# A change to a kernel

A Trainium2 kernel in raw Bass. Each change is traced through the code before it is run; then its result is given, and at the end why.

## The inputs

From the reference program:

~~~python
kernel_name = 'mk_decoder_preln_d2_seqx_r8_ee9d0e'
~~~

The reference program's inputs, by name, type and shape:

~~~text
x: float32 [2, 512, 128]
ctx_1024: float32 [2, 154, 128]
mask_BxSxS2_bk1: bool [2, 512, 154]
L0_attn_w_qkv: float32 [384, 128]
L0_attn_w_proj: float32 [128, 128]
L0_attn_q_norm_w: float32 [8]
L0_attn_k_norm_w: float32 [8]
L0_xattn_Wq: float32 [128, 1024]
L0_xattn_Wk: float32 [128, 1024]
L0_xattn_Wv: float32 [128, 1024]
L0_xattn_Wo: float32 [1024, 128]
L0_xattn_bo: float32 [128]
L0_ffn_ln1_w: float32 [128]
L0_ffn_c_attn_w: float32 [128, 384]
L0_ffn_c_proj_w: float32 [128, 128]
L0_ffn_ln2_w: float32 [128]
L0_ffn_router_w: float32 [128, 8]
L0_ffn_w1: float32 [128, 2048]
L0_ffn_w2: float32 [2048, 128]
L1_xattn_Wq: float32 [128, 128]
L1_xattn_bq: float32 [128]
L1_xattn_Wk: float32 [128, 128]
L1_xattn_bk: float32 [128]
L1_xattn_Wv: float32 [128, 128]
L1_xattn_bv: float32 [128]
L1_ffn_rw1: float32 [128, 128]
L1_ffn_rb1: float32 [128]
L1_ffn_rw2: float32 [128, 8]
L1_ffn_rb2: float32 [8]
L1_ffn_we1: float32 [8, 128, 512]
L1_ffn_be1: float32 [8, 512]
L1_ffn_we2: float32 [8, 512, 128]
L1_ffn_be2: float32 [8, 128]
~~~

## The kernel

This version passes the check below. Parts that the changes do not touch are left out, as marked.

~~~python
from contextlib import ExitStack
import concourse.bass as bass
from concourse import mybir
P = 128
NB = 2
NT = 4
TOK = NT * P
CTX = 154
REM = CTX - P
RP = 32
HC = CTX // 2
H = 16
HD = 8
# ... lines 14 to 17 left out
SLOT = 64
E = 8
# ... lines 20 to 26 left out
L1X_SCALE = P ** -0.5
ALU = mybir.AluOpType
ACT = mybir.ActivationFunctionType
FP = mybir.dt.float32
BF = mybir.dt.bfloat16
U8 = mybir.dt.uint8
AX = mybir.AxisListType.X
CHUNKS = [[(0, 0)], [(1, 0), (3, 384)], [(2, 0)]]
PT_AT = [0, TOK, 2 * TOK, TOK + 384]
C_ID, C_CAUSAL, C_CAUSALT, C_COS, C_SIN, C_TRI, C_END = 0, 128, 640, 768, 800, 832, 896
def decoder(nc, a, out):
    with ExitStack() as ctx:
        def sb(name, shape, dt=FP):
            return ctx.enter_context(nc.sbuf_tensor(name, shape, dt))
# ... lines 41 to 45 left out
        bank = [ctx.enter_context(nc.psum_tensor(f"bank{i}", [P, 512], FP)) for i in range(8)]
        con = sb("con", [P, C_END])
        ident = con[:, C_ID:C_ID + P]
# ... lines 49 to 60 left out
        ctxT = sb("ctxT", [P, NB * CTX])
        mask8 = sb("mask8", [P, NB * NT, CTX], U8)
        mask = sb("mask", [P, NB * NT, CTX])
        rows = sb("rows", [P, 4, P])
        bo, ln1_w, ln2_w, bv_row = (rows[:, i, :] for i in range(4))
        rb2 = sb("rb2", [P, E])
        cols = sb("cols", [P, 3 + E * F1])
        bq, bk, rb1, be1 = cols[:, 0:1], cols[:, 1:2], cols[:, 2:3], cols[:, 3:3 + E * F1]
        wq_l1 = sb("wq_l1", [P, 3, P])
# ... lines 70 to 82 left out
        zT = sb("zT", [P, NB, TOK])
# ... lines 84 to 99 left out
        slots = sb("slots", [P, 2, NT * H * SLOT], BF)
        qs, ks = (slots[:, i, :].rearrange("p (n c) -> p n c", c=SLOT) for i in range(2))
        v9 = sb("v9", [P, NT, H, 32])
        o_quad = sb("o_quad", [P, TOK])
        qkT = sb("qkT", [P, 3, 3 * TOK], BF)
        qmT = sb("qmT", [P, 2, TOK], BF)
        s_scr = sb("s_scr", [P, 2, TOK], BF)
        top = sb("top", [P, 2, NT, 2])
        pT = sb("pT", [P, 2, 2, 5 * TOK // 2])
        rsum = sb("rsum", [P, NT, 4])
        o_tok = sb("o_tok", [P, NT, P])
        oT = sb("oT", [P, TOK])
        kTx = sb("kTx", [P, NB, XC, CTX])
        wide = sb("wide", [P, 8, TOK])
        qTx = oxT = hT = wide
# ... lines 115 to 117 left out
        flat = pT[:].rearrange("p a h n -> p (a h n)")
        xpT = flat[:, 0:4 * TOK].rearrange("p (a h q) -> p a h q", a=2, h=2)
        xrT = flat[0:2 * RP, 4 * TOK:6 * TOK].rearrange("p (a q) -> p a q", a=2)
        xp = flat[:, 6 * TOK:6 * TOK + 8 * CTX].rearrange("p (a h k) -> p a h k", a=4, h=2)
        xq = o_quad[:, 0:8 * RP].rearrange("p (a h k) -> p a h k", a=4, h=2)
        xs = flat[:, 6 * TOK + 8 * CTX:6 * TOK + 12 * CTX].rearrange("p (a h k) -> p a h k", a=2, h=2)
        rT = sb("rT", [P, TOK])
        logit = sb("logit", [P, NT, E])
        g_max = sb("g_max", [P, NT])
        g_e = sb("g_e", [P, NT, E])
        g_cmp = sb("g_cmp", [P, NT * E, E])
        g_eq = sb("g_eq", [P, NT * E, E])
        g_rank = sb("g_rank", [P, NT * E])
# ... lines 131 to 155 stand in the diff
            ("x", x[:], a["x"].rearrange("b (t p) c -> p (b t) c", p=P)),
            ("con", con[:], a["con"]),
            ("att0", w_qkv[0][:], a["w_qkvT"]),
            ("qk_w", qk_w[:, 0, :], a["qn"].to_broadcast([P, HD])),
            ("qk_w", qk_w[:, 1, :], a["kn"].to_broadcast([P, HD])),
            ("ctx", ctxT[:], a["ctxT"]),
            ("wk_x", wk_x, a["xWk"]),
            ("wv_x", wv_x, a["xWv"]),
            ("l1kv", wq_l1[:], a["l1_wqkv"].rearrange("j p c -> p j c")),
            ("cols", cols[:], a["cols"]),
            ("rows", rows[:, 0, :], a["bo"].to_broadcast([P, P])),
            ("rows", rows[:, 1, :], a["ln1"].to_broadcast([P, P])),
            ("rows", rows[:, 2, :], a["ln2"].to_broadcast([P, P])),
            ("rows", rows[:, 3, :], a["bv"].to_broadcast([P, P])),
# ... lines 170 to 188 left out
        def loaded(eng, group):
            eng.wait_ge(sem(f"load_{group}"), group_size[group])
        x_stored = sem("x_stored")
        z_ready = sem("z_ready")
        x_added = sem("x_added")
# ... lines 194 to 200 left out
        def _(sp):
            for group, dst, src in loads:
                if group == "moe1":
                    sp.wait_ge(x_added, 4)
                sp.dma_start(dst, src).then_inc(sem(f"load_{group}"), 16)
            out_v = out.rearrange("b (t p) c -> p (b t) c", p=P)
            for b in range(NB):
                sp.wait_ge(x_added, 12 + b + 1)
                sp.dma_start(out_v[:, tiles(b), :], x[:, tiles(b), :]).then_inc(x_stored, 16)
            sp.wait_ge(x_stored, 16 * NB)
        @block.tensor
        def _(pe):
            mm, tr = nc.tensor.matmul, nc.tensor.transpose
            def context():
# ... lines 215 to 219 left out
                loaded(pe, "ctx")
                loaded(pe, "wk_x")
                for b in range(NB):
                    for c in range(XC):
                        o = start()
                        mm(o[:, 0:CTX], wk_x[:, c * P:c * P + P], ctxT[:, b * CTX:b * CTX + CTX],
# ... lines 226 to 254 left out
            def turn_z(s, b):
                pe.wait_ge(z_ready, 2 * s + b + 1)
# ... lines 257 to 259 left out
            def transpose_z(s, b):
                turn_z(s, b)
                pe.wait_ge(zT_ready, zt_index(s, b) + 1)
            def causal_attention(s, b):
# ... lines 264 to 267 left out
                if s == 2 or b == 1:
                    pe.wait_ge(x_added, 2 * s + b)
# ... lines 270 to 288 left out
                def turn_qm(u):
                    g = NP * b + u
                    pe.wait_ge(S("max_ready"), g + 1)
# ... lines 292 to 309 left out
                def scores(u, c):
                    g = NP * b + u
                    m = 6 * g + c
                    if m >= 3:
                        pe.wait_ge(S("pT_ready"), m - 2)
# ... lines 315 to 321 left out
                def values(u, j):
                    g = NP * b + u
                    if j == 0:
                        if u % 2 == 0 and g:
                            pe.wait_ge(S("o_done"), g // 2)
                        pe.wait_ge(S("pT_ready"), 6 * (g + 1))
# ... lines 328 to 332 left out
                    if j == NT - 1:
                        last.then_inc(S("o_full"), 1)
# ... lines 335 to 380 left out
            def cross_attention(b):
# ... lines 382 to 384 left out
                pe.wait_ge(x_added, 2 + b)
                for c in range(XC):
                    n = XC * b + c
                    if c >= 2:
                        pe.wait_ge(S("q_ready"), n - 1)
                    mm(bank[c % 2][:], wq_x[:, c * P:c * P + P], zT[:, b, :], start=True, stop=True)\
                        .then_inc(S("q_full"), 1)
                pe.wait_ge(S("q_ready"), XC * (b + 1))
                def scores(i):
# ... lines 394 to 401 left out
                    last.then_inc(S("s_full"), 1)
                def transposes(i):
# ... lines 404 to 406 left out
                    if g % 2 == 0 and g >= 4:
                        pe.wait_ge(S("pT_ready"), g // 2 - 1)
# ... lines 409 to 414 left out
                    if g % 2:
                        last.then_inc(S("pT_full"), 1)
                    last = tr(bank[6][0:2 * RP, t * P:t * P + P], xq[:, g % 4].rearrange("p h k -> p (h k)"), ident)
                    last.then_inc(S("rT_full"), 1)
                def values(c, part):
                    g = XC * b + c
                    if part == 0:
                        pe.wait_ge(S("pT_ready"), 2 * g + 2)
# ... lines 423 to 427 left out
                    else:
                        pe.wait_ge(S("rT_ready"), g + 1)
                        mm(bank[7][:], vr[:, b, c, :], xrT[:, g % 2, :], start=False, stop=True,
                           skip_group_check=True).then_inc(S("o_full"), 1)
# ... lines 432 to 448 left out
            def experts(s):
                n, fc = (0, F0) if s == 3 else (1, F1)
                S = lambda name: sem(f"m{s}_{name}")
                def router_input(b):
                    if s == 3:
                        return
                    mm(bank[0][:], rw1[:], zT[:, b, :], start=True, stop=True).then_inc(S("r_full"), 1)
                def logits(b):
# ... lines 457 to 460 left out
                    src, w = (zT[:, b, :], router) if s == 3 else (rT, rw2)
                    for t in range(NT):
                        last = mm(bank[1][:, t * E:t * E + E], src[:, t * P:t * P + P], w[:],
                                  start=True, stop=True)
                    last.then_inc(S("logit_full"), 1)
                def hidden(g):
                    b, e = divmod(g, E)
                    for c in range(fc):
# ... lines 469 to 472 left out
                        mm(bank[2 + m % 4][:], w1[n][:, f * P:f * P + P], zT[:, b, :],
                           start=True, stop=True).then_inc(S("h_full"), 1)
                def down(g):
# ... lines 476 to 479 left out
                    for t in range(NT):
                        for c in range(fc):
                            last = mm(bank[6 + g % 2][:, t * P:t * P + P],
# ... lines 483 to 485 left out
                def turn_gates(b):
                    pe.wait_ge(S("gate_ready"), b + 1)
                    for t in range(NT):
                        last = tr(bank[0][0:E, t * P:t * P + P], gate[:, b, t, :], ident)
                    last.then_inc(S("gT_full"), 1)
                def second_bias(b):
# ... lines 492 to 494 left out
                    else:
                        pe.wait_ge(x_added, 2 * s + b)
                    for t in range(NT):
                        last = mm(bank[1][:, t * P:t * P + P], gateT[:, t * P:t * P + P], be2[:],
                                  start=True, stop=True)
                    last.then_inc(S("be2_full"), 1)
                pe.wait_ge(x_added, 2 * s)
                transpose_z(s, 0)
                loaded(pe, "router" if s == 3 else "l1r")
                router_input(0)
                logits(0)
                loaded(pe, "moe0" if s == 3 else "moe1")
                for g in range(NB * E + 1):
# ... lines 508 to 510 left out
                        pe.wait_ge(zT_ready, zt_index(s, 1) + 1)
                        router_input(1)
                    if g:
                        down(g - 1)
                    if g == 0:
                        turn_z(s, 1)
                    if g == 1:
                        logits(1)
                    if s == 6 and g % E == BIAS_STEP and g < NB * E:
# ... lines 520 to 579 stand in the diff
            context()
            for b in range(NB):
                if b == 0:
                    pe.wait_ge(pre_done, PRE)
                causal_attention(0, b)
            for b in range(NB):
                cross_attention(b)
# ... lines 587 to 596 stand in the diff
            af = nc.scalar.activation
            own = sem("act_own")
            own_n = [0]
            def link(ins):
                own_n[0] += 1
                ins.then_inc(own, 1)
                act.wait_ge(own, own_n[0])
            norms = [0]
            def use_log_exp():
                nc.scalar.preload_act_table_set("natural_log_exp_and_others")
            def layer_norm():
                norms[0] += 1
                act.wait_ge(log_in, norms[0])
                link(af(ln_log[:], ln_var[:], ACT.Ln))
                af(ln_r0[:], ln_log[:], ACT.Exp, scale=-0.5).then_inc(log_out, 1)
            def copy_zT(s, b):
                act.wait_ge(zT_full, zt_index(s, b) + 1)
                nc.scalar.copy(zT[:, b, :], bank[0][:]).then_inc(zT_ready, 1)
            def context():
                i = 0
                for b in range(NB):
                    for c in range(XC):
                        i += 1
                        act.wait_ge(pre_full, i)
                        nc.scalar.copy(kTx[:, b, c, :], bank[(i - 1) % 4][:, 0:CTX]).then_inc(pre_done, 1)
                act.wait_ge(setup, 1)
                for b in range(NB):
                    for w in range(2):
                        i += 1
                        act.wait_ge(pre_full, i)
                        nc.scalar.copy(vx[:, b, 8 * w:8 * w + 8, :],
# ... lines 628 to 631 left out
                    for h in range(2):
                        r = slice(RP * h, RP * h + REM)
                        last = nc.scalar.copy(vr[r, b, :, XD * h:XD * h + XD],
                                              bank[(i - 1) % 4][r, :].rearrange("p (c d) -> p c d", d=XD))
                    last.then_inc(pre_done, 1)
                loaded(act, "cols")
                for b in range(NB):
                    i += 1
                    act.wait_ge(pre_full, i)
                    af(k1T[:, b, :], bank[(i - 1) % 4][:, 0:CTX], ACT.Identity, bias=bk).then_inc(pre_done, 1)
                    for h in range(2):
                        i += 1
                        act.wait_ge(pre_full, i)
                        nc.scalar.copy(v1[:, b, h, :], bank[(i - 1) % 4][0:HC, 0:P]).then_inc(pre_done, 1)
            def causal_attention(s, b):
                S = lambda name: sem(f"a{s}_{name}")
                copy_zT(s, b)
                for t in range(2):
# ... lines 650 to 652 left out
                    af(qk[:, 0, rows_t, :], src[:, 0], ACT.Copy, scale=1.0 if s == 0 else SELF_SCALE)
                    nc.scalar.copy(qk[:, 1, rows_t, :], src[:, 1])
                    nc.scalar.copy(v9[:, t, :, 0:HD], src[:, 2]).then_inc(S("qk_copied"), 1)
                if s == 0:
                    act.wait_ge(S("rms_in"), b + 1)
                    link(af(rms_l[:], rms_v[:], ACT.Ln))
                    af(rms_0[:], rms_l[:], ACT.Exp, scale=-0.5).then_inc(S("rms_out"), 1)
                act.wait_ge(S("qk_ready"), b + 1)
                n = NT * H
                def parts(i, dst, at, times):
                    src = (qk[:, i] if at == 0 else rest[:, i]).unsqueeze(2).to_broadcast([P, n, times, HD])
                    return nc.scalar.copy(dst[:, :, at:at + times * HD].rearrange("p n (r d) -> p n r d", r=times), src)
# ... lines 665 to 680 left out
                def copy_qmT(u):
                    g = NP * b + u
                    act.wait_ge(S("qm_full"), g + 1)
                    nc.scalar.copy(qmT[:, g % 2, :], bank[0][:].bitcast(BF)[:, 0:TOK]).then_inc(S("qm_turned"), 1)
# ... lines 685 to 688 left out
                for u in range(NP):
                    g = NP * b + u
                    if g >= 2:
                        act.wait_ge(S("o_full"), g - 1)
                    for c in range(6):
# ... lines 694 to 696 left out
                        af(pT[:, g % 2, c // 3, at:at + w], bank[4 + m % 3][:, 0:w], ACT.Exp)\
                            .then_inc(S("pT_ready"), 1)
# ... lines 699 to 703 left out
                nc.scalar.copy(oT[:, :], bank[0][:]).then_inc(S("oT_ready"), 1)
            def cross_attention(b):
                S = lambda name: sem(f"x_{name}")
                copy_zT(1, b)
                for c in range(XC):
                    act.wait_ge(S("q_full"), XC * b + c + 1)
                    nc.scalar.copy(qTx[:, c, :], bank[c % 2][:]).then_inc(S("q_ready"), 1)
                n = XC * NT
                def exps(i):
# ... lines 713 to 716 left out
                    for hh in range(2):
                        last = af(xp[:, g % 4, hh, 0:CTX], xs[:, g % 2, hh, :], ACT.Exp,
                                  bias=xneg[:, g % 2, hh:hh + 1], scale=-1.0,
                                  accum_out=xsum[:, g % 4, hh:hh + 1])
                    last.then_inc(S("p_ready"), 1)
                def copy_pT(k):
                    g = n // 2 * b + k
                    act.wait_ge(S("pT_full"), g + 1)
                    if g >= 4:
                        act.wait_ge(S("o_full"), g // 2 - 1)
                    at = g % 2 * 2 * P
                    nc.scalar.copy(xpT[:, g // 2 % 2, :, at:at + 2 * P].rearrange("p h (t q) -> p t h q", t=2),
                                   bank[4 + g % 2][:].rearrange("p (t h q) -> p t h q", t=2, h=2))\
                        .then_inc(S("pT_ready"), 1)
# ... lines 731 to 735 left out
            def experts(s):
                fc = F0 if s == 3 else F1
                S = lambda name: sem(f"m{s}_{name}")
                def router_input(b):
                    if s == 6:
                        act.wait_ge(S("r_full"), b + 1)
                        af(rT[:], bank[0][:], ACT.Silu, bias=rb1).then_inc(S("r_ready"), 1)
                def exp_logits(b):
                    act.wait_ge(S("gate_in"), b + 1)
                    af(g_e[:], logit[:], ACT.Exp).then_inc(S("gate_out"), 1)
                copy_zT(s, 0)
                router_input(0)
                exp_logits(0)
                for g in range(NB * E):
                    for c in range(fc):
# ... lines 751 to 755 left out
                        if s == 3:
                            ins = af(hT[:, m % 8, :], bank[2 + m % 4][:], ACT.Gelu)
                        else:
                            ins = af(hT[:, m % 8, :], bank[2 + m % 4][:], ACT.Silu, bias=be1[:, f:f + 1])
                        ins.then_inc(S("h_ready"), 1)
                    if g == 0:
                        copy_zT(s, 1)
                    if g == 1:
                        router_input(1)
                    if g == 2:
                        exp_logits(1)
                    if s == 6 and g % E == BIAS_STEP:
                        act.wait_ge(S("gT_full"), g // E + 1)
                        nc.scalar.copy(gateT[:], bank[0][0:E, :]).then_inc(S("gT_ready"), 1)
                    if s == 3 and g == E + 1:
                        use_log_exp()
                        layer_norm()
# ... lines 773 to 817 stand in the diff
            context()
            def batches(s, stage):
                for b in range(NB):
                    stage(b)
                    layer_norm()
                    if s == 1:
                        layer_norm()
            batches(0, lambda b: causal_attention(0, b))
# ... lines 826 to 833 stand in the diff
            for hh in range(2):
                other = slice(SLOT * (1 - hh), SLOT * (1 - hh) + SLOT)
                last = nc.gpsimd.memset(qkT[other, :, (1 + hh) * TOK:(2 + hh) * TOK], 0.0)
            last.then_inc(sem("zeroed"), 1)
            for g in range(NB * XC * NT):
                pool.wait_ge(sem("x_rs_ready"), g + 1)
                nc.gpsimd.tensor_tensor(xq[:, g % 4, :, 0:REM], xp[:, g % 4, :, P:CTX],
                                        xrs[:, g % 4, :].unsqueeze(2).to_broadcast([P, 2, REM]), ALU.mult)
                p = xp[:, g % 4, :, 0:P]
                nc.gpsimd.tensor_tensor(p, p, xrs[:, g % 4, :].unsqueeze(2).to_broadcast([P, 2, P]), ALU.mult)\
                    .then_inc(sem("x_p_normed"), 1)
        @block.vector
        def _(dve):
            v = nc.vector
            own = sem("dve_own")
            own_n = [0]
            def link(ins):
                own_n[0] += 1
                ins.then_inc(own, 1)
                dve.wait_ge(own, own_n[0])
            norms = [0]
            def inverse_root(r, r0, var, tmp):
                link(v.tensor_tensor(tmp, r0, r0, ALU.mult))
                link(v.tensor_tensor(tmp, tmp, var, ALU.mult))
                link(v.tensor_scalar(tmp, tmp, -0.5, 1.5, ALU.mult, ALU.add))
                link(v.tensor_tensor(r, r0, tmp, ALU.mult))
            def layer_norm(b, src, dst, weight=None, done=None):
                norms[0] += 1
                for t in range(NT):
                    ins = v.bn_stats(ln_stats[:, t, :], src[:, NT * b + t, :])
                link(ins)
                for t in range(NT):
                    ins = v.bn_aggr(ln_mv[:, t, :], ln_stats[:, t, :])
                link(ins)
                v.tensor_scalar(ln_var[:], ln_mv[:, :, 1], EPS_LN, None, ALU.add).then_inc(log_in, 1)
                dve.wait_ge(log_out, norms[0])
                dve.wait_ge(log_in, norms[0])
                inverse_root(ln_r[:], ln_r0[:], ln_var[:], ln_t[:])
                for t in range(NT):
                    ins = v.tensor_scalar(dst[:, NT * b + t, :], src[:, NT * b + t, :], ln_mv[:, t, 0:1],
                                          ln_r[:, t:t + 1], ALU.subtract, ALU.mult)
                if weight is not None:
                    link(ins)
                    d = dst[:, tiles(b), :]
                    ins = v.tensor_tensor(d, d, weight.unsqueeze(1).to_broadcast([P, NT, P]), ALU.mult)
                if done is None:
                    link(ins)
                else:
                    ins.then_inc(done, 1)
            def next_input(s, b):
                if s == 2:
                    loaded(dve, "rows")
                    layer_norm(b, x, y)
                    layer_norm(b, y, z, ln1_w, done=z_ready)
                elif s == 3:
                    layer_norm(b, y, z, ln2_w, done=z_ready)
                else:
                    layer_norm(b, x, z, done=z_ready)
            def make_constants():
                loaded(dve, "con")
                v.tensor_copy(ident_bf[:], ident)
# ... lines 895 to 901 left out
                loaded(dve, "qk_w")
# ... lines 903 to 912 left out
            def causal_attention(s, b):
                S = lambda name: sem(f"a{s}_{name}")
                for t in range(2, NT):
# ... lines 916 to 921 left out
                    ins = v.tensor_copy(v9[:, t, :, 0:HD], src[:, 2])
                ins.then_inc(S("v_ready"), 1)
# ... lines 924 to 962 left out
                def maximum(n_item):
# ... lines 964 to 978 left out
                    v.scalar_tensor_tensor(q_t[:, :, :, TERM * HD + 1], top[:, g % 2], -1.0,
                                           q_t[:, :, :, TERM * HD], ALU.mult, ALU.subtract)\
                        .then_inc(S("max_ready"), 1)
                def copy_quad(k):
                    dve.wait_ge(S("o_full"), NP * b + 2 * k + 2)
                    v.tensor_copy(o_quad[:], bank[7][:]).then_inc(S("quad_ready"), 1)
                def outputs(k):
# ... lines 986 to 989 left out
                    v.tensor_tensor(dst, o[:, :, :, 0:HD], rsum[:].unsqueeze(3).to_broadcast([P, NT, 4, HD]),
                                    ALU.mult).then_inc(S("o_done"), 1)
# ... lines 992 to 1007 left out
                v.tensor_tensor(dst[:, tiles(b), :], dst[:, tiles(b), :],
                                bank[7][:].rearrange("p (t c) -> p t c", t=NT), ALU.add).then_inc(x_added, 1)
                dve.wait_ge(x_added, 2 * s + b + 1)
            def cross_attention(b):
# ... lines 1012 to 1017 left out
                def maxima(i):
                    g = n * b + i
                    t = i % NT
                    dve.wait_ge(S("s_full"), g + 1)
                    if g >= 2:
                        dve.wait_ge(S("p_ready"), g - 1)
                    for hh in range(2):
                        ins = v.tensor_tensor_reduce(xs[:, g % 2, hh, :], bank[2 * (g % 2) + hh][:, 0:CTX],
                                                     mask[:, NT * b + t, :], -X_SCALE, -LOWEST, ALU.add,
                                                     ALU.min, xneg[:, g % 2, hh:hh + 1])
                    ins.then_inc(S("max_done"), 1)
                def invert(i):
                    g = n * b + i
                    dve.wait_ge(S("p_ready"), g + 1)
                    v.reciprocal(xrs[:, g % 4, :], xsum[:, g % 4, :]).then_inc(S("rs_ready"), 1)
                def copy_rT(c):
                    g = XC * b + c
                    dve.wait_ge(S("rT_full"), NT * (g + 1))
                    if g >= 2:
                        dve.wait_ge(S("o_full"), g - 1)
                    v.tensor_copy(xrT[:, g % 2, :], bank[6][0:2 * RP, :]).then_inc(S("rT_ready"), 1)
                def copy_oT(c):
                    g = XC * b + c
                    dve.wait_ge(S("o_full"), g + 1)
# ... lines 1042 to 1053 left out
                xb = x[:, tiles(b), :]
                loaded(dve, "rows")
                link(v.tensor_tensor(xb, xb, bo.unsqueeze(1).to_broadcast([P, NT, P]), ALU.add))
                dve.wait_ge(S("proj_full"), b + 1)
                v.tensor_tensor(xb, xb, bank[7][:].rearrange("p (t c) -> p t c", t=NT), ALU.add)\
                    .then_inc(x_added, 1)
                dve.wait_ge(x_added, 2 + b + 1)
            def gate_logits(s, b):
# ... lines 1062 to 1066 left out
                else:
                    loaded(dve, "l1r")
                    link(v.tensor_tensor(logit[:], src, rb2[:].unsqueeze(1).to_broadcast([P, NT, E]), ALU.add))
                link(v.tensor_reduce(g_max[:], logit[:], AX, ALU.max))
                v.tensor_tensor(logit[:], logit[:], g_max[:].unsqueeze(2).to_broadcast([P, NT, E]), ALU.subtract)\
                    .then_inc(S("gate_in"), 1)
            def gates(s, b):
# ... lines 1074 to 1076 left out
                if s == 3:
                    link(v.tensor_reduce(g_sum[:], g_e[:], AX, ALU.add))
                    link(v.reciprocal(g_sum[:], g_sum[:]))
                    link(v.tensor_tensor(g_e[:], g_e[:], g_sum[:].unsqueeze(2).to_broadcast([P, NT, E]), ALU.mult))
                by = g_e if s == 3 else logit
                for t in range(NT):
# ... lines 1083 to 1087 left out
                    ins = v.tensor_tensor(ge, ge, tri, ALU.mult)
                link(ins)
                link(v.tensor_tensor(g_cmp[:], g_cmp[:], g_eq[:], ALU.add))
                link(v.tensor_reduce(g_rank[:], g_cmp[:], AX, ALU.add))
                ge = g_e[:].rearrange("p t e -> p (t e)")
                link(v.scalar_tensor_tensor(ge, g_rank[:], 1.5, ge, ALU.is_lt, ALU.mult))
                link(v.tensor_reduce(g_sum[:], g_e[:], AX, ALU.add))
                link(v.reciprocal(g_sum[:], g_sum[:]))
                v.tensor_tensor(gate[:, b], g_e[:], g_sum[:].unsqueeze(2).to_broadcast([P, NT, E]), ALU.mult)\
                    .then_inc(S("gate_ready"), 1)
                dve.wait_ge(S("gate_ready"), b + 1)
            def experts(s):
# ... lines 1100 to 1104 left out
                for g in range(NB * E):
                    b, e = divmod(g, E)
                    dve.wait_ge(S("e_full"), g + 1)
                    for t in range(NT):
                        dst = total[:, NT * b + t, :]
                        ins = v.scalar_tensor_tensor(dst, bank[6 + g % 2][:, t * P:t * P + P], gate[:, b, t, e:e + 1],
                                                     dst, ALU.mult, ALU.add)
                    ins.then_inc(S("e_done"), 1)
                    dve.wait_ge(S("e_done"), g + 1)
                    if g == 1:
                        gates(s, 1)
                    if e < E - 1:
                        continue
                    tb, xb = total[:, tiles(b), :], x[:, tiles(b), :]
                    if s == 6:
                        dve.wait_ge(S("be2_full"), b + 1)
                        link(v.tensor_tensor(tb, tb, bank[1][:].rearrange("p (t c) -> p t c", t=NT), ALU.add))
                    v.tensor_tensor(xb, xb, tb, ALU.add).then_inc(x_added, 1)
# ... lines 1123 to 1183 stand in the diff
                    next_input(s + 1, b)
            batches(0, lambda b: causal_attention(0, b))
# ... lines 1186 to 1193 stand in the diff
VALUES_AFTER_ODD = ((), (), (0,), (1,), (2,), (3,))
BIAS_STEP = 4
def zt_index(s, b):
    return 2 * s + b - (2 if s > 4 else 0)
def kernel(**inputs):
    import numpy as np
    import concourse.bacc as bacc
    from concourse.bass_utils import run_bass_kernel_spmd
    def arr(name):
# ... lines 1203 to 1206 left out
    con[:, C_CAUSAL + TOK - P:C_CAUSAL + TOK] = np.where(r[None, :] <= r[:, None], 0.0, -3.0e38)
    con[:, C_CAUSALT:C_CAUSALT + P] = np.where(r[:, None] <= r[None, :], 0.0, -3.0e38)
    freqs = np.float32(32.0) ** (-np.arange(0, HD, 2, dtype=np.float32) / np.float32(HD))
    ang = np.arange(TOK, dtype=np.float32)[:, None] * freqs[None, :].astype(np.float32)
# ... lines 1211 to 1218 left out
    ins = {
        "x": arr("x"), "con": con, "w_qkvT": arr("L0_attn_w_qkv").T, "w_projT": arr("L0_attn_w_proj").T,
        "qn": arr("L0_attn_q_norm_w").reshape(1, HD), "kn": arr("L0_attn_k_norm_w").reshape(1, HD),
        "ctxT": arr("ctx_1024").reshape(NB * CTX, P).T, "xWq": arr("L0_xattn_Wq"), "xWk": arr("L0_xattn_Wk"),
# ... lines 1223 to 1234 left out
    for name, value in ins.items():
# ... lines 1236 to 1239 left out
    out = nc.dram_tensor("out_x", (NB, TOK, P), FP, kind="ExternalOutput").ap()
# ... lines 1241 to 1243 left out
~~~

## The check

Each version is built for the chip and then run in the instruction-level simulator with its race detector on. The run must end, and the outputs must be finite and agree with the reference within bounds. A version can fail by a data race, a semaphore race, a deadlock, NaN or inf, wrong values, a read of memory that it has not written, or a refusal by the build. The simulator fills memory that was never written with NaN and refuses most reads of bytes that still belong to an earlier tile. The race detector takes semaphore waits and drains, with what follows from them, as order. Queue order serves between TensorE's matmuls and transposes, except in the row-tile case below; on another engine it does not order a compute instruction's write after an earlier compute instruction's read, whatever the distance. It also counts as data races, when nothing orders them, two engines on one PSUM bank and 32-partition quadrant, reads included; two matmuls from different row tiles of one tiling mode into one bank and quadrant; and two Pool instructions in which different Q7 cores both read or both write the same 16 partitions, the cores being counted from each operand's start partition. A wait on an engine's compute instruction covers its earlier compute instructions. Most reads of SBUF or PSUM bytes last written under another tensor's name are refused, padding included.

## Change 1, to the kernel above

~~~diff
--- before.py
+++ after.py
@@ -131,25 +131,17 @@
         g_sum = sb("g_sum", [P, NT])
         gate = sb("gate", [P, NB, NT, E])
         gateT = sb("gateT", [E, TOK])
-        a_max = sb("a_max", [P, NT])
-        a_e = wide[:, 0, :].rearrange("p (t c) -> p t c", t=NT)
-        a_sum = sb("a_sum", [P, NT])
-        a_log = sb("a_log", [P, NT])
-        a_nb = sb("a_nb", [P, NT])
-        a_p = wide[:, 1, :].rearrange("p (t c) -> p t c", t=NT)
-        a_lp = wide[:, 2, :].rearrange("p (t c) -> p t c", t=NT)
-        a_scr = wide[:, 3, :].rearrange("p (t c) -> p t c", t=NT)
-        a_ent = sb("a_ent", [P, NT])
-        a_nent = sb("a_nent", [P, NT])
-        a_pT = wide[:, 4, :]
-        a_lpT = wide[:, 5, :]
-        b_p, b_pT = (slots[:, i, :].bitcast(FP).rearrange("p (t k) -> p t k", t=NT) for i in range(2))
-        b_sum = sb("b_sum", [P, NT])
-        b_rs = sb("b_rs", [P, NT])
+        a_max, a_sum, a_log, a_nb, a_ent, a_nent, b_sum, b_rs, c_max, c_neg = (
+            sb(name, [P, NB, NT]) for name in ("a_max", "a_sum", "a_log", "a_nb", "a_ent", "a_nent",
+                                               "b_sum", "b_rs", "c_max", "c_neg"))
+        a_p, a_lp = ([wide[:, 4 * b + i, :].rearrange("p (t c) -> p t c", t=NT) for b in range(NB)] for i in range(2))
+        a_pT, a_lpT = ([wide[:, 4 * b + i, :] for b in range(NB)] for i in (2, 3))
+        a_scr = [flat[:, (8 + b) * TOK:(9 + b) * TOK].rearrange("p (t c) -> p t c", t=NT) for b in range(NB)]
+        b_p, b_pT = ([slots[:, i, :].bitcast(FP).rearrange("p (t k) -> p t k", t=NT),
+                      flat[:, 4 * i * TOK:4 * (i + 1) * TOK].rearrange("p (t k) -> p t k", t=NT)] for i in range(2))
+        q1T = [oT[:], o_tok[:].rearrange("p t c -> p (t c)")]
         k1T = sb("k1T", [P, NB, CTX])
         v1 = sb("v1", [HC, NB, 2, P])
-        c_max = sb("c_max", [P, NT])
-        c_neg = sb("c_neg", [P, NT])
         def tiles(b):
             return slice(NT * b, NT * b + NT)
         loads = [
@@ -520,60 +512,71 @@
                         turn_gates(g // E)
                     if s == 6 and g % E == BIAS_STEP + 1 and g < NB * E:
                         second_bias(g // E)
-            def divergence_attention(b):
+            def divergence_attention():
                 S = lambda name: sem(f"d_{name}")
-                pe.wait_ge(x_added, 8 + b)
-                pe.wait_ge(S("p_ready"), NT * (b + 1))
-                for t in range(NT):
-                    last = tr(bank[0][:, t * P:t * P + P], a_p[:, t, :], ident)
-                last.then_inc(S("t_full"), 1)
-                pe.wait_ge(S("lp_ready"), NT * (b + 1))
-                for t in range(NT):
-                    last = tr(bank[1][:, t * P:t * P + P], a_lp[:, t, :], ident)
-                last.then_inc(S("t_full"), 1)
-                pe.wait_ge(S("t_ready"), 2 * (b + 1))
-                for t in range(NT):
-                    mm(bank[2 + t][:], a_pT[:, t * P:t * P + P], a_lpT, start=True, stop=True)\
-                        .then_inc(S("s_full"), 1)
-                for t in range(NT):
-                    pe.wait_ge(S("e_ready"), NT * b + t + 1)
-                    g = NT * b + t
-                    if t >= 2:
-                        pe.wait_ge(S("eT_ready"), g - 1)
-                    for j in range(NT):
-                        last = tr(bank[t % 2][:, j * P:j * P + P], b_p[:, t, j * P:j * P + P], ident)
-                    last.then_inc(S("eT_full"), 1)
-                for t in range(NT):
-                    pe.wait_ge(S("eT_ready"), NT * b + t + 1)
-                    for j in range(NT):
-                        last = mm(bank[7][:, t * P:t * P + P], b_pT[:, t, j * P:j * P + P],
-                                  z[:, NT * b + j, :], start=(j == 0), stop=(j == NT - 1))
-                last.then_inc(S("o_full"), 1)
-            def cross_attention_1(b):
+                pe.wait_ge(x_added, 8)
+                own = [(bank[0], bank[1]), (bank[6], bank[7])]
+                for b in range(NB):
+                    pe.wait_ge(S("p_ready"), NT * (b + 1))
+                    for t in range(NT):
+                        last = tr(own[b][0][:, t * P:t * P + P], a_p[b][:, t, :], ident)
+                    last.then_inc(S("t_full"), 1)
+                    pe.wait_ge(S("lp_ready"), NT * (b + 1))
+                    for t in range(NT):
+                        last = tr(own[b][1][:, t * P:t * P + P], a_lp[b][:, t, :], ident)
+                    last.then_inc(S("t_full"), 1)
+                for b in range(NB):
+                    pe.wait_ge(S("t_ready"), 2 * (b + 1))
+                    for t in range(NT):
+                        if b:
+                            pe.wait_ge(S("e_ready"), NT * (b - 1) + t + 1)
+                        mm(bank[2 + t][:], a_pT[b][:, t * P:t * P + P], a_lpT[b], start=True, stop=True)\
+                            .then_inc(S("s_full"), 1)
+                for b in range(NB):
+                    for t in range(NT):
+                        g = NT * b + t
+                        pe.wait_ge(S("e_ready"), g + 1)
+                        if t >= 2:
+                            pe.wait_ge(S("eT_ready"), g - 1)
+                        for j in range(NT):
+                            last = tr(own[b][t % 2][:, j * P:j * P + P], b_p[b][:, t, j * P:j * P + P], ident)
+                        last.then_inc(S("eT_full"), 1)
+                for b in range(NB):
+                    pe.wait_ge(S("eT_ready"), NT * (b + 1))
+                    for t in range(NT):
+                        for j in range(NT):
+                            last = mm(own[b][0][:, t * P:t * P + P], b_pT[b][:, t, j * P:j * P + P],
+                                      z[:, NT * b + j, :], start=(j == 0), stop=(j == NT - 1))
+                    last.then_inc(S("o_full"), 1)
+            def cross_attention_1():
                 S = lambda name: sem(f"c_{name}")
-                transpose_z(5, b)
-                pe.wait_ge(x_added, 10 + b)
-                mm(bank[1][:], wq_l1[:, 0, :], zT[:, b, :], start=True, stop=True).then_inc(S("q_full"), 1)
-                pe.wait_ge(S("q_ready"), b + 1)
-                for t in range(NT):
-                    last = mm(bank[2 + t // 2][:, t % 2 * CTX:t % 2 * CTX + CTX], oT[:, t * P:t * P + P],
-                              k1T[:, b, :], start=True, stop=True)
-                last.then_inc(S("s_full"), 1)
-                for t in range(NT):
-                    pe.wait_ge(S("p_ready"), NT * b + t + 1)
-                    o = bank[4 + t // 2]
-                    for h in range(2):
-                        k = 2 * (t % 2) + h
-                        last = tr(o[0:HC, k * P:k * P + P], b_p[:, t, h * HC:h * HC + HC], ident)
-                    if t % 2:
+                for b in range(NB):
+                    transpose_z(5, b)
+                    pe.wait_ge(x_added, 8 + b + 1)
+                    mm(bank[6 if b else 1][:], wq_l1[:, 0, :], zT[:, b, :], start=True, stop=True)\
+                        .then_inc(S("q_full"), 1)
+                    pe.wait_ge(S("q_ready"), b + 1)
+                    for t in range(NT):
+                        last = mm(bank[2 + 2 * b + t // 2][:, t % 2 * CTX:t % 2 * CTX + CTX],
+                                  q1T[b][:, t * P:t * P + P], k1T[:, b, :], start=True, stop=True)
+                    last.then_inc(S("s_full"), 1)
+                for b in range(NB):
+                    for i in range(2):
+                        pe.wait_ge(S("p_ready"), NT * b + 2 * i + 2)
+                        for k in range(NT):
+                            t, h = 2 * i + k // 2, k % 2
+                            last = tr(bank[2 + 2 * b + i][0:HC, k * P:k * P + P],
+                                      b_p[b][:, t, h * HC:h * HC + HC], ident)
                         last.then_inc(S("pT_full"), 1)
-                pe.wait_ge(S("pT_ready"), 2 * (b + 1))
-                for t in range(NT):
-                    for h in range(2):
-                        k = 2 * (t % 2) + h
-                        last = mm(bank[7][:, t * P:t * P + P], b_pT[0:HC, t // 2, k * P:k * P + P],
-                                  v1[:, b, h, :], start=(h == 0), stop=(h == 1))
-                last.then_inc(S("o_full"), 1)
+                for b in range(NB):
+                    pe.wait_ge(S("pT_ready"), 2 * (b + 1))
+                    for t in range(NT):
+                        for h in range(2):
+                            k = 2 * (t % 2) + h
+                            last = mm(bank[1 if b else 7][:, t * P:t * P + P],
+                                      b_pT[b][0:HC, t // 2, k * P:k * P + P],
+                                      v1[:, b, h, :], start=(h == 0), stop=(h == 1))
+                    last.then_inc(S("o_full"), 1)
             pe.wait_ge(setup, 1)
             pe.wait_ge(sem("zeroed"), 1)
             loaded(pe, "con")
@@ -587,10 +590,8 @@
             for b in range(NB):
                 causal_attention(2, b)
             experts(3)
-            for b in range(NB):
-                divergence_attention(b)
-            for b in range(NB):
-                cross_attention_1(b)
+            divergence_attention()
+            cross_attention_1()
             experts(6)
         @block.scalar
         def _(act):
@@ -773,45 +774,55 @@
                 if s == 3:
                     use_log_exp()
                     layer_norm()
-            def divergence_attention(b):
+            def divergence_attention():
                 S = lambda name: sem(f"d_{name}")
-                act.wait_ge(S("max_ready"), b + 1)
-                for t in range(NT):
-                    ins = af(a_e[:, t, :], z[:, NT * b + t, :], ACT.Exp, bias=a_max[:, t:t + 1],
-                             accum_out=a_sum[:, t:t + 1])
-                link(ins)
-                af(a_log[:], a_sum[:], ACT.Ln).then_inc(S("log_ready"), 1)
-                act.wait_ge(S("nb_ready"), b + 1)
-                if b:
-                    act.wait_ge(S("t_full"), 2 * b)
-                for t in range(NT):
-                    af(a_p[:, t, :], z[:, NT * b + t, :], ACT.Exp, bias=a_nb[:, t:t + 1])\
-                        .then_inc(S("p_ready"), 1)
-                act.wait_ge(S("t_full"), 2 * b + 1)
-                nc.scalar.copy(a_pT, bank[0][:]).then_inc(S("t_ready"), 1)
-                act.wait_ge(S("t_full"), 2 * b + 2)
-                nc.scalar.copy(a_lpT, bank[1][:]).then_inc(S("t_ready"), 1)
-                act.wait_ge(S("ent_ready"), b + 1)
-                for t in range(NT):
-                    act.wait_ge(S("s_full"), NT * b + t + 1)
-                    af(b_p[:, t, :], bank[2 + t][:], ACT.Exp, bias=a_nent[:, t:t + 1],
-                       accum_out=b_sum[:, t:t + 1]).then_inc(S("e_ready"), 1)
-                for t in range(NT):
-                    act.wait_ge(S("eT_full"), NT * b + t + 1)
-                    nc.scalar.copy(b_pT[:, t, :], bank[t % 2][:]).then_inc(S("eT_ready"), 1)
-            def cross_attention_1(b):
+                for b in range(NB):
+                    act.wait_ge(S("max_ready"), b + 1)
+                    for t in range(NT):
+                        ins = af(a_scr[b][:, t, :], z[:, NT * b + t, :], ACT.Exp, bias=a_max[:, b, t:t + 1],
+                                 accum_out=a_sum[:, b, t:t + 1])
+                    link(ins)
+                    af(a_log[:, b, :], a_sum[:, b, :], ACT.Ln).then_inc(S("log_ready"), 1)
+                for b in range(NB):
+                    act.wait_ge(S("nb_ready"), b + 1)
+                    for t in range(NT):
+                        af(a_p[b][:, t, :], z[:, NT * b + t, :], ACT.Exp, bias=a_nb[:, b, t:t + 1])\
+                            .then_inc(S("p_ready"), 1)
+                for b in range(NB):
+                    act.wait_ge(S("t_full"), 2 * b + 1)
+                    nc.scalar.copy(a_pT[b], bank[6 if b else 0][:]).then_inc(S("t_ready"), 1)
+                    act.wait_ge(S("t_full"), 2 * b + 2)
+                    nc.scalar.copy(a_lpT[b], bank[7 if b else 1][:]).then_inc(S("t_ready"), 1)
+                for b in range(NB):
+                    act.wait_ge(S("ent_ready"), b + 1)
+                    for t in range(NT):
+                        act.wait_ge(S("s_full"), NT * b + t + 1)
+                        af(b_p[b][:, t, :], bank[2 + t][:], ACT.Exp, bias=a_nent[:, b, t:t + 1],
+                           accum_out=b_sum[:, b, t:t + 1]).then_inc(S("e_ready"), 1)
+                for b in range(NB):
+                    for t in range(NT):
+                        act.wait_ge(S("eT_full"), NT * b + t + 1)
+                        nc.scalar.copy(b_pT[b][:, t, :], bank[6 * b + t % 2][:]).then_inc(S("eT_ready"), 1)
+            def cross_attention_1():
                 S = lambda name: sem(f"c_{name}")
-                copy_zT(5, b)
-                act.wait_ge(S("q_full"), b + 1)
-                af(oT[:, :], bank[1][:], ACT.Identity, bias=bq).then_inc(S("q_ready"), 1)
-                act.wait_ge(S("neg_ready"), b + 1)
-                for t in range(NT):
-                    af(b_p[:, t, 0:CTX], bank[2 + t // 2][:, t % 2 * CTX:t % 2 * CTX + CTX], ACT.Exp,
-                       bias=c_neg[:, t:t + 1], scale=L1X_SCALE, accum_out=b_sum[:, t:t + 1])\
-                        .then_inc(S("p_ready"), 1)
-                for i in range(2):
-                    act.wait_ge(S("pT_full"), 2 * b + i + 1)
-                    nc.scalar.copy(b_pT[0:HC, i, :], bank[4 + i][0:HC, :]).then_inc(S("pT_ready"), 1)
+                def queries(b):
+                    copy_zT(5, b)
+                    act.wait_ge(S("q_full"), b + 1)
+                    af(q1T[b], bank[6 if b else 1][:], ACT.Identity, bias=bq).then_inc(S("q_ready"), 1)
+                queries(0)
+                layer_norm()
+                for b in range(NB):
+                    if b:
+                        queries(1)
+                    act.wait_ge(S("neg_ready"), b + 1)
+                    for t in range(NT):
+                        af(b_p[b][:, t, 0:CTX], bank[2 + 2 * b + t // 2][:, t % 2 * CTX:t % 2 * CTX + CTX], ACT.Exp,
+                           bias=c_neg[:, b, t:t + 1], scale=L1X_SCALE, accum_out=b_sum[:, b, t:t + 1])\
+                            .then_inc(S("p_ready"), 1)
+                for b in range(NB):
+                    for i in range(2):
+                        act.wait_ge(S("pT_full"), 2 * b + i + 1)
+                        nc.scalar.copy(b_pT[b][0:HC, i, :], bank[2 + 2 * b + i][0:HC, :]).then_inc(S("pT_ready"), 1)
             use_log_exp()
             layer_norm()
             layer_norm()
@@ -826,8 +837,11 @@
             batches(1, cross_attention)
             batches(2, lambda b: causal_attention(2, b))
             experts(3)
-            batches(4, divergence_attention)
-            batches(5, cross_attention_1)
+            divergence_attention()
+            layer_norm()
+            cross_attention_1()
+            layer_norm()
+            layer_norm()
             experts(6)
         @block.gpsimd
         def _(pool):
@@ -1123,61 +1137,67 @@
                     dve.wait_ge(x_added, 2 * s + b + 1)
                     if s == 3:
                         next_input(4, b)
-            def divergence_attention(b):
+            def divergence_attention():
                 S = lambda name: sem(f"d_{name}")
-                zb = z[:, tiles(b), :]
-                v.tensor_reduce(a_max[:], zb, AX, ALU.max, negate=True).then_inc(S("max_ready"), 1)
-                dve.wait_ge(S("max_ready"), b + 1)
-                dve.wait_ge(S("log_ready"), b + 1)
-                v.tensor_tensor(a_nb[:], a_max[:], a_log[:], ALU.subtract).then_inc(S("nb_ready"), 1)
-                dve.wait_ge(S("nb_ready"), b + 1)
-                if b:
-                    dve.wait_ge(S("t_full"), 2 * b)
-                for t in range(NT):
-                    v.tensor_scalar(a_lp[:, t, :], z[:, NT * b + t, :], a_nb[:, t:t + 1], None, ALU.add)\
-                        .then_inc(S("lp_ready"), 1)
-                dve.wait_ge(S("lp_ready"), NT * (b + 1))
-                dve.wait_ge(S("p_ready"), NT * (b + 1))
-                for t in range(NT):
-                    ins = v.tensor_tensor_reduce(a_scr[:, t, :], a_p[:, t, :], a_lp[:, t, :], 1.0, 0.0, ALU.mult,
-                                                 ALU.add, a_ent[:, t:t + 1])
-                link(ins)
-                v.tensor_scalar(a_nent[:], a_ent[:], -1.0, None, ALU.mult).then_inc(S("ent_ready"), 1)
-                dve.wait_ge(S("e_ready"), NT * (b + 1))
-                link(v.reciprocal(b_rs[:], b_sum[:]))
-                dve.wait_ge(S("o_full"), b + 1)
+                for b in range(NB):
+                    v.tensor_reduce(a_max[:, b, :], z[:, tiles(b), :], AX, ALU.max, negate=True)\
+                        .then_inc(S("max_ready"), 1)
+                for b in range(NB):
+                    dve.wait_ge(S("max_ready"), b + 1)
+                    dve.wait_ge(S("log_ready"), b + 1)
+                    v.tensor_tensor(a_nb[:, b, :], a_max[:, b, :], a_log[:, b, :], ALU.subtract)\
+                        .then_inc(S("nb_ready"), 1)
+                    dve.wait_ge(S("nb_ready"), b + 1)
+                    for t in range(NT):
+                        v.tensor_scalar(a_lp[b][:, t, :], z[:, NT * b + t, :], a_nb[:, b, t:t + 1], None, ALU.add)\
+                            .then_inc(S("lp_ready"), 1)
+                for b in range(NB):
+                    dve.wait_ge(S("lp_ready"), NT * (b + 1))
+                    dve.wait_ge(S("p_ready"), NT * (b + 1))
+                    for t in range(NT):
+                        ins = v.tensor_tensor_reduce(a_scr[b][:, t, :], a_p[b][:, t, :], a_lp[b][:, t, :], 1.0, 0.0,
+                                                     ALU.mult, ALU.add, a_ent[:, b, t:t + 1])
+                    link(ins)
+                    v.tensor_scalar(a_nent[:, b, :], a_ent[:, b, :], -1.0, None, ALU.mult)\
+                        .then_inc(S("ent_ready"), 1)
+                for b in range(NB):
+                    dve.wait_ge(S("e_ready"), NT * (b + 1))
+                    link(v.reciprocal(b_rs[:, b, :], b_sum[:, b, :]))
+                for b in range(NB):
+                    add_normed(4, b, S("o_full"), bank[6 if b else 0])
+            def add_normed(s, b, full, o):
+                dve.wait_ge(full, b + 1)
                 for t in range(NT):
                     xt = x[:, NT * b + t, :]
-                    ins = v.scalar_tensor_tensor(xt, bank[7][:, t * P:t * P + P], b_rs[:, t:t + 1], xt,
+                    ins = v.scalar_tensor_tensor(xt, o[:, t * P:t * P + P], b_rs[:, b, t:t + 1], xt,
                                                  ALU.mult, ALU.add)
                 ins.then_inc(x_added, 1)
-                dve.wait_ge(x_added, 8 + b + 1)
-            def cross_attention_1(b):
+                dve.wait_ge(x_added, 2 * s + b + 1)
+                next_input(s + 1, b)
+            def cross_attention_1():
                 S = lambda name: sem(f"c_{name}")
-                if b == 0:
-                    for bb in range(NB):
-                        for h in range(2):
-                            link(v.tensor_tensor(v1[:, bb, h, :], v1[:, bb, h, :], bv_row[0:HC, :], ALU.add))
-                dve.wait_ge(S("s_full"), b + 1)
-                for i in range(2):
-                    ins = v.tensor_reduce(c_max[:, 2 * i:2 * i + 2],
-                                          bank[2 + i][:, 0:2 * CTX].rearrange("p (t k) -> p t k", t=2), AX, ALU.max)
-                link(ins)
-                v.tensor_scalar(c_neg[:], c_max[:], -L1X_SCALE, None, ALU.mult).then_inc(S("neg_ready"), 1)
-                dve.wait_ge(S("p_ready"), NT * (b + 1))
-                link(v.reciprocal(b_rs[:], b_sum[:]))
-                dve.wait_ge(S("o_full"), b + 1)
-                for t in range(NT):
-                    xt = x[:, NT * b + t, :]
-                    ins = v.scalar_tensor_tensor(xt, bank[7][:, t * P:t * P + P], b_rs[:, t:t + 1], xt,
-                                                 ALU.mult, ALU.add)
-                ins.then_inc(x_added, 1)
-                dve.wait_ge(x_added, 10 + b + 1)
+                for b in range(NB):
+                    dve.wait_ge(S("s_full"), b + 1)
+                    for i in range(2):
+                        ins = v.tensor_reduce(c_max[:, b, 2 * i:2 * i + 2], bank[2 + 2 * b + i][:, 0:2 * CTX]
+                                              .rearrange("p (t k) -> p t k", t=2), AX, ALU.max)
+                    link(ins)
+                    v.tensor_scalar(c_neg[:, b, :], c_max[:, b, :], -L1X_SCALE, None, ALU.mult)\
+                        .then_inc(S("neg_ready"), 1)
+                for b in range(NB):
+                    dve.wait_ge(S("p_ready"), NT * (b + 1))
+                    link(v.reciprocal(b_rs[:, b, :], b_sum[:, b, :]))
+                for b in range(NB):
+                    add_normed(5, b, S("o_full"), bank[1 if b else 7])
             loaded(dve, "x")
             for b in range(NB):
                 next_input(0, b)
             make_constants()
             dve.wait_ge(pre_done, PRE)
+            loaded(dve, "rows")
+            for b in range(NB):
+                for h in range(2):
+                    link(v.tensor_tensor(v1[:, b, h, :], v1[:, b, h, :], bv_row[0:HC, :], ALU.add))
             def batches(s, stage):
                 for b in range(NB):
                     stage(b)
@@ -1186,8 +1206,8 @@
             batches(1, cross_attention)
             batches(2, lambda b: causal_attention(2, b))
             experts(3)
-            batches(4, divergence_attention)
-            batches(5, cross_attention_1)
+            divergence_attention()
+            cross_attention_1()
             experts(6)
 PRE = NB * (XC + 3 + 3)
 VALUES_AFTER_EVEN = ((), (), (), (0,), (1,), (2, 3))
~~~

### Trace

1. Hunks in order.
 - Buffers: the statistics become `[P, NB, NT]`; `a_p/a_lp/a_pT/a_lpT` take `wide` rows 4b..4b+3; `a_scr` takes `flat` (pT) columns (8+b)*512; `b_p/b_pT` for b=0 are the `slots` halves, for b=1 `flat` 0..2047 and 2048..4095; `q1T` is `oT` and `o_tok`.
 - PE: both stages become functions over both batches, with banks 0,1 / 6,7 private and 2..5 shared (divergence), and 1,6,2..5,7 (cross).
 - ACT: same split; explicit `layer_norm()` calls replace `batches(4/5)`.
 - DVE: `add_normed` calls `next_input`; the `v1` bias add moves to setup.

2. Space. `flat` is 2*2*1280 = 5120 floats. `a_scr[1]` ends at 10*512 = 5120, `b_pT[1]` at 4096, `a_scr[0]` covers 4096..4607. All fit and are disjoint. A `slots` half is 4*16*64 = 4096 bf16 = 2048 floats = 4 x 512. Removed: 10 tensors of 16 bytes; added: 10 of 32 bytes, so growth is small.

3. Do names change on shared bytes? `a_p` lies in `wide`, `a_scr` in `pT`, `q1T[1]` in `o_tok`: all are views of one tensor, so the owner's name does not change. Each is written before it is read: ACT writes `a_scr` and `a_p`, DVE writes `a_lp`, ACT writes `a_pT`, `b_p`, `b_pT`, `q1T`.

4. DVE's start of divergence. x_added counts: s=0:2, s=1:4, s=2:6, s=3:8. PE waits `x_added` 8. Before, DVE ran `next_input(4, b)` inside experts(3), and still does under `if s == 3`. `z` for b=0 is written with `done=z_ready`; does `tensor_reduce(a_max[:, 0], z)` follow it with a wait? The old stage read z the same way, with only later DVE work between: for b=0, experts of batch 1 wait on `e_done` after the z increment, and a wait on an engine's compute instruction covers its earlier compute instructions. For b=1 the old order was `next_input(4,1)`, then stage 0, with many waits, then stage 1. Now `next_input(4, 1)` ends with `ins.then_inc(z_ready, 1)`, and the next DVE instructions are the a_max reduces: b=0 reads tiles(0), then b=1 reads tiles(1), with no wait between the write of z tiles 4..7 and that read. The first wait, `dve.wait_ge(S("max_ready"), 1)`, comes after both reduces. The Trainium skill's VectorE page says the DRAIN does not make a same-engine read-after-write safe and that a semaphore is needed.

5. Can the printed lines supply that wait? `layer_norm`: `if done is None: link(ins) else: ins.then_inc(done, 1)`; no wait follows. `next_input` for s=4 takes the `else:` branch, `layer_norm(b, x, z, done=z_ready)`, and returns. In experts(3), `next_input(4, b)` is the last printed line of the loop (`if s == 3:` then the call), and in the main list `experts(3)` precedes `divergence_attention()`. No line is left out after the `next_input` call inside that function: the hunk shows `def divergence_attention():` directly after it.

6. Is the rule as the check applies it tighter or looser? The check says: "The race detector takes semaphore waits and drains, with what follows from them, as order. Queue order serves between TensorE's matmuls and transposes ...; on another engine it does not order a compute instruction's write after an earlier compute instruction's read, whatever the distance." That names write-after-read explicitly. For read-after-write on one engine, the kernel's own habit is `link(...)` after each producer, e.g. `link(v.tensor_tensor(tmp, r0, r0, ALU.mult))`. An old parallel: `layer_norm(b, y, z, ...)` for s=3 has no reader on DVE. For s=4, b=0 the reader in the old code came after waits. In the old code for b=1, `dve.wait_ge(S("max_ready"), 1)` in stage 0 was on a later DVE instruction, which covers the z write. So the passing code always had a wait there.

7. Could a drain or an intervening op be credited? The last write is of `z[:, 7, :]` by a `tensor_scalar`; between it and the reading reduce stands one DVE instruction, the b=0 reduce over tiles 0..3. The skill page says one intervening DVE op removed the stale read in its measurement, but the detector accepts only waits and drains; an intervening op is neither. The last of the `bn_stats` inside `layer_norm` is linked, which covers the earlier ones, yet only the four final `tensor_scalar` writes matter, and they carry one increment on `z_ready` that DVE never awaits before the reduce.

8. Other z readers: ACT waits `max_ready` b+1, which covers earlier DVE instructions. DVE's `a_lp` reads follow the `max_ready` wait, so only the reduce is exposed.

9. Remaining places, divergence on PE. Bank 0 and 1 for b=0, 6 and 7 for b=1: experts(3) used 6,7, read by DVE up to x_added 8, which PE awaits. Banks 2..5 in batch 1 wait `e_ready` t+1, after ACT read them. Transposes back into bank 0 follow `t_ready` >= 2 through `e_ready`. The values matmul into bank 0 waits `eT_ready` 4, then 8, so ACT's reads of banks 0 and 6 are finished. These close.

10. `wide` in divergence against experts(3)'s `hT`: ACT writes `a_p[0]` into rows 0 after `nb_ready`, which follows all expert x_adds on DVE, so PE's hT reads are done. `a_lp[0]` by DVE likewise follows `e_done`. ACT's `a_scr` first write and DVE's later write: DVE waits `p_ready`, later than ACT's first exps, so it is ordered.

11. Cross stage. PE turns z into bank 0 after `z_ready` for s=5, b=0; that comes after DVE's read of bank 0 in `add_normed(4, 0)`. Bank 6 in b=1 waits `x_added` 10, after DVE read bank 6. `x_added` for b=0 is 9. Banks 2..5 were last read by ACT exps long before. Bank 7 for the b=0 output and bank 1 for b=1 follow their readers. `next_input(5, 0)` writes z tiles 0..3 after PE's `o_full` 1; z tiles 4..7 after `o_full` 2.

12. ACT `layer_norm` order: after divergence one call (5,0); then in cross `queries(0)`, `layer_norm()` (5,1), then two calls for s=6. DVE performs 5,0 then 5,1 before the c_max work, and PE reaches batch 1 after `z_ready`. Counts agree, so no deadlock appears. `next_input(6, 0)` and `(6, 1)` follow in order.

13. The `v1` add moved to setup waits `pre_done` PRE and `loaded(dve, "rows")`; `rows` is early in the loads, with no dependence on DVE. It closes.

14. Ranking. The one open fault is the DVE reduce of `z[:, tiles(1), :]` with no wait after `layer_norm(1, x, z, done=z_ready)` wrote it; it holds on every schedule because the instruction stream is fixed. The rest closes. What remains uncertain is whether the detector reports a same-engine read-after-write that queue order alone separates; it takes only waits and drains as order on VectorE. The forecast is a data race on `z`, at the start of the divergence stage.

Verdict before the run: it fails with a data race (chance of passing: 14 in 100).

### Result

The version failed with a data race.

~~~text
RaceCondition: Single-core race (core 0)
READ(z) without proper synchronization with prior op WRITE(z) which is DVE instruction #1406, but this READ is only synchronized with DVE instructions through #1405.
Prior Instruction I-8086 : DVE TensorScalarPtr wait:S[dve_own]>=202 out=[dt.float32@z_set+512:[[1024, 128], [1, 128]]] in=[dt.float32@x_set+512:[[1024, 128], [1, 128]], dt.float32@ln_mv_set:[[8, 128], [1, 1]], dt.float32@ln_r_set:[[4, 128], [1, 1]]] op0=AluOpType.subtract reverse0=False op1=AluOpType.mult reverse1=False apply_transpose=False is_tensor_scalar_addr=False is_scalar_tensor_tensor=False is_tensor_tensor_scan=False negate_second_output=False 
Current Instruction I-8091 : DVE TensorReduce out=[dt.float32@a_max_set+4:[[8, 128], [1, 4]]] in=[dt.float32@z_set+512:[[1024, 128], [128, 4], [1, 128]]] op=AluOpType.max axis=AxisListType.X negate=True  update:S[d_max_ready]++1
~~~

## Trying a fix

Step 4 found it: the race's READ at `z_set+512`, updating `d_max_ready`, is the b=1 `a_max` reduce, synchronized through DVE #1405; the WRITE, #1406, is `layer_norm`'s tile 4. The repair must await `z_ready` 9 + b before each reduce, covering all four tile writes.

~~~diff
--- before.py
+++ after.py
@@ -1141,4 +1141,5 @@
                 S = lambda name: sem(f"d_{name}")
                 for b in range(NB):
+                    dve.wait_ge(z_ready, 2 * 4 + b + 1)
                     v.tensor_reduce(a_max[:, b, :], z[:, tiles(b), :], AX, ALU.max, negate=True)\
                         .then_inc(S("max_ready"), 1)
~~~

Each `next_input` adds one to `z_ready`, so stage 4 brings it to 9 and 10, on the last normalising write of each batch. The new waits ask for exactly these counts, already issued ahead on DVE, so they cannot deadlock. They cover tiles 0..3 and 4..7. The remaining risk is a second fault in the new bank, `flat` or cross-stage order that this race hid; the printed waits there appear to close. Chance of passing: 88 in 100.

The patched version passed the check.

The run confirms that the race is gone and that no second fault was hidden behind it; the patched version was not run on a chip. The patch cures the fault: the b=1 reduce now follows awaited writes of z. The b=0 wait for 9 repeats order that the second batch's `e_done` waits already give. No part of the change is given up, and the printed code shows no other place to mend.

## Why change 1 failed

The deciding rule comes from the check and the message: on VectorE only waits and drains order a read after a write. In the passing kernel the whole of stage 0, with waits such as the one on `max_ready`, stood between the write of z tiles 4..7 and the b=1 reduce. The b=0 tiles still have the `e_done` waits of the second batch.

On a chip the outcome is unclear and not run: the Trainium skill's VectorE page calls same-engine read-after-write unsafe without a semaphore, yet measured one intervening DVE op as removing the stale read, and the b=0 reduce intervenes here.

The trace in hindsight. Step 4 decided it, and step 5 confirmed that no printed line supplies the missing wait.

The first result settles the doubt of steps 7 and 14: the detector does report a same-engine read after a write on VectorE, even with the b=0 reduce between. The patched version passed with the rest of the change in place, which agrees with the places that steps 9 to 13 closed.

Recounts agree: ten tensors go from 16 to 32 bytes, PE awaits `x_added` at 9 and 10 in the cross stage, and ACT makes four norm calls, as the replaced `batches(4)` and `batches(5)` did.

To carry over. When a per-batch VectorE stage is regrouped so that all batches' first instructions come together, check that each one still has a wait or a drain between it and the instruction on the same engine that wrote what it reads, especially where that writer's increment is awaited only by another engine.
